# A change to a kernel

A Trainium2 kernel in Tile for eight cores. Each change is traced through the code before it is run; then its result is given, and at the end why.

## The inputs

From the reference program:

~~~python
kernel_name = 'mk_perceiver_d1_seqx_r4_5c6122'
~~~

The reference program's inputs, by name, type and shape, before any split over the cores:

~~~text
x: bfloat16 [8, 64, 256]
ctx_1024: bfloat16 [8, 1601, 256]
L0_xattn_Wq: bfloat16 [256, 256]
L0_xattn_bq: bfloat16 [256]
L0_xattn_Wk: bfloat16 [256, 256]
L0_xattn_bk: bfloat16 [256]
L0_xattn_Wv: bfloat16 [256, 256]
L0_xattn_bv: bfloat16 [256]
L0_xattn_Wo: bfloat16 [256, 256]
L0_xattn_bo: bfloat16 [256]
L0_attn_key: bfloat16 [4, 512, 256]
L0_attn_value: bfloat16 [4, 512, 256]
L0_attn_in_proj_weight: bfloat16 [768, 256]
L0_attn_out_proj_weight: bfloat16 [256, 256]
L0_ffn_Wg: bfloat16 [256, 8]
L0_ffn_bg: bfloat16 [8]
L0_ffn_W1: bfloat16 [8, 256, 1024]
L0_ffn_b1: bfloat16 [8, 1024]
L0_ffn_W2: bfloat16 [8, 1024, 256]
L0_ffn_b2: bfloat16 [8, 256]
~~~

## The kernel

This version passes the check below.

~~~python
from concourse import mybir
from concourse.libnrt import PhysicalAddress, get_dma_mask_from_physical, logical_to_physical_core_id
BF = mybir.dt.bfloat16
F32 = mybir.dt.float32
ACT = mybir.ActivationFunctionType
ALU = mybir.AluOpType
AX = mybir.AxisListType
NCH = 13
GROUPS = ([0], [1, 2, 3], [4], [5, 6], [7], [8], [9, 10], [11, 12])
VGROUPS = ([0], [1, 2], [3, 4], [5, 6], [7, 8], [9, 10], [11, 12])
def input_shard_spec():
    b = (("core_a", "core_b", "hbm"), None, None)
    return {"x": b, "ctx_1024": b}
def kernel(tc, ins, outs):
    nc = tc.nc
    out = outs[0]
    with (
        tc.sbuf_pool(name="const", bufs=1) as cp,
        tc.sbuf_pool(name="big", bufs=1) as bp,
        tc.sbuf_pool(name="work", bufs=3) as wp,
        tc.psum_pool(name="ps", bufs=1) as psum,
    ):
        body(tc, nc, ins, out, cp, bp, wp, psum)
def kp_of(ch):
    return 128 if ch < 12 else 65
def body(tc, nc, ins, out, cp, bp, wp, psum):
    V, S, P, T, D = nc.vector, nc.scalar, nc.gpsimd, nc.tensor, nc.sync
    order = tc.manual_schedule(engines={T.engine, V.engine, S.engine, P.engine})
    order.__enter__()
    wz = cp.tile([128, 128], BF, name="wz")
    V.memset(wz[:], 0.0)
    bqk = cp.tile([128, 2, 256], BF, name="bqk")
    V.memset(bqk[:], 0.0)
    ident = cp.tile([128, 128], BF, name="ident")
    V.memset(ident[:], 0.0)
    ones = cp.tile([128, 128], BF, name="ones")
    V.memset(ones[:], 1.0)
    bmask = cp.tile([128, 8, 64], BF, name="bmask")
    V.memset(bmask[:], 0.25)
    eps = cp.tile([128, 1], F32, name="eps")
    V.memset(eps[:], 1e-5)
    va, va_t = {}, {}
    for sub in VGROUPS:
        t = bp.tile([128, 2, 16, 17], BF, name=f"va{sub[0]}")
        V.memset(t[:, :, :, 16:17], 1.0)
        va_t[sub[0]] = t
        for i, ch in enumerate(sub):
            va[ch] = t[:, i]
    b2 = cp.tile([128, 256], BF, name="b2")
    V.memset(b2[:], 0.0)
    b1 = cp.tile([128, 8, 128], BF, name="b1")
    V.memset(b1[:], 0.0)
    def load_t(name, ap):
        t = bp.tile([128, 2, ap.shape[0]], BF, name=name)
        D.dma_start_transpose(out=t[:], in_=ap)
        return t
    x_sb = bp.tile([64, 256], BF, name="x_sb")
    D.dma_start(out=x_sb[:], in_=ins["x"][0])
    wk = bp.tile([128, 2, 256], BF, name="wk")
    P.dma_start(out=wk[:], in_=ins["L0_xattn_Wk"].rearrange("(c p) i -> p c i", p=128))
    wq = bp.tile([128, 2, 256], BF, name="wq")
    S.dma_start(out=wq[:], in_=ins["L0_xattn_Wq"].rearrange("(c p) i -> p c i", p=128))
    P.affine_select(out=ident[:], in_=ident[:], compare_op=ALU.not_equal, fill=1.0, base=0,
                    pattern=[[-1, 128]], channel_multiplier=1)
    P.dma_start(out=bqk[0:1, 0].rearrange("o (j a d) -> o j a d", a=2, d=16), in_=ins["L0_xattn_bq"].rearrange("(o a j d) -> o j a d", o=1, a=2, d=16))
    P.dma_start(out=bqk[0:1, 1].rearrange("o (j a d) -> o j a d", a=2, d=16), in_=ins["L0_xattn_bk"].rearrange("(o a j d) -> o j a d", o=1, a=2, d=16))
    bv = cp.tile([128, 256], BF, name="bv")
    P.dma_start(out=bv[:], in_=ins["L0_xattn_bv"].rearrange("(o d) -> o d", o=1).to_broadcast([128, 256]))
    S.preload_act_table_set("natural_log_exp_and_others")
    cin = ins["ctx_1024"][0]
    ctxT = {}
    lateT = {}
    ctxT[0] = load_t("ctxT0", cin[0:512])
    wvT = load_t("wvT", ins["L0_xattn_Wv"][:, :])
    ctxT[4] = load_t("ctxT4", cin[512:1024])
    ctxT[8] = bp.tile([128, 2, 592], BF, name="ctxT8")
    D.dma_start_transpose(out=ctxT[8][:, :, 0:576], in_=cin[1024:1600])
    with nc.allow_non_contiguous_dma(reason="the last key, transposed"):
        D.dma_start(out=ctxT[8][:, :, 576:577], in_=cin[1600:1601].rearrange("o (k p) -> p k o", p=128))
    w1, w2 = [], []
    def load_w1(e):
        a = bp.tile([128, 2, 1024], BF, name=f"w1_{e}")
        D.dma_start(out=a[:], in_=ins["L0_ffn_W1"][e].rearrange("(k p) h -> p k h", p=128))
        w1.append(a)
    def load_w2(e):
        a = bp.tile([128, 8, 256], BF, name=f"w2_{e}")
        D.dma_start(out=a[:], in_=ins["L0_ffn_W2"][e].rearrange("(j p) d -> p j d", p=128))
        w2.append(a)
    lateT["woT"] = load_t("woT", ins["L0_xattn_Wo"][:, :])
    load_w1(0)
    load_w2(0)
    wiT = load_t("wiT", ins["L0_attn_in_proj_weight"][:, :])
    load_w1(1)
    load_w2(1)
    lateT["wo2T"] = load_t("wo2T", ins["L0_attn_out_proj_weight"][:, :])
    for load in (load_w1, load_w2):
        for e in range(2, 8):
            load(e)
    P.affine_select(out=bmask[:], in_=bmask[:], compare_op=ALU.is_ge, fill=0.0, base=0,
                    pattern=[[-16, 8], [0, 64]], channel_multiplier=1)
    P.affine_select(out=bmask[:], in_=bmask[:], compare_op=ALU.is_ge, fill=0.0, base=15,
                    pattern=[[16, 8], [0, 64]], channel_multiplier=-1)
    rings = {"s": ["s0", "s1", "s2", "s3"], "m": ["m0", "m1", "m2"]}
    state = {"first": True, "safe": False}
    chk = cp.tile([128, 2, 8], F32, name="chk")
    def bank(dtype=F32, cols=512):
        tag = rings["m"].pop(0)
        rings["m"].append(tag)
        return psum.tile([128, cols], dtype, tag=tag, name="mbank")
    def copy(eng, o, i):
        if eng is S:
            S.activation(o, i, ACT.Copy)
        else:
            eng.tensor_copy(o, i)
    def transpose_w(src, name, engs):
        dst = bp.tile([128, 2, 256], BF, name=name)
        def part(k):
            ps = bank(BF, 256)
            for c in range(2):
                T.transpose(ps[:, c * 128:(c + 1) * 128], src[:, c, k * 128:(k + 1) * 128], ident[:])
            copy(engs[k], dst[:, k].rearrange("p (j a d) -> p a j d", a=2, d=16), ps[:].rearrange("p (a j d) -> p a j d", a=2, d=16))
        return dst, part
    def warm(n, dst=None):
        if state["safe"]:
            return
        if dst is None:
            ps = bank(F32, 128)
            for _ in range(n):
                T.matmul(ps[:], wz[:], wz[:], start=True, stop=True)
        else:
            for _ in range(n):
                T.matmul(dst[:, 0:128], wz[:], wz[:], start=False, stop=False, skip_group_check=True)
    def stats(xin):
        st = wp.tile([64, 6], F32, tag="st", name="st")
        V.bn_stats(st[:], xin)
        mv = wp.tile([64, 2], F32, tag="mv", name="mv")
        V.bn_aggr(mv[:], st[:])
        lv = wp.tile([64, 1], F32, tag="lv", name="lv")
        S.activation(lv[:], mv[:, 1:2], ACT.Ln, bias=eps[0:64])
        rs = wp.tile([64, 1], F32, tag="rs", name="rs")
        S.activation(rs[:], lv[:], ACT.Exp, scale=-0.5)
        xc = wp.tile([64, 256], BF, tag="xc", name="xc")
        V.tensor_scalar(xc[:], xin, mv[:, 0:1], None, op0=ALU.subtract)
        dg = wp.tile([64, 64], BF, tag="dg", name="dg")
        V.tensor_scalar(dg[:], ident[0:64, 0:64], rs[:], None, op0=ALU.mult)
        return xc, dg
    def xpose(xc_dg, name, dup=False, dst=None, split=False):
        xc, dg = xc_dg
        ps = bank(F32, 128)
        pv = ps[:].rearrange("p (k t) -> p k t", k=2)
        for k in range(2):
            T.matmul(pv[:, k], xc[:, k * 128:(k + 1) * 128], dg[:], start=True, stop=True)
        xT = bp.tile([128, 2, 64], BF, name=name)[:] if dst is None else dst
        if split:
            for k in range(2):
                V.tensor_copy(xT[:, k], pv[:, k])
        else:
            V.tensor_copy(xT, pv)
        if not dup:
            return xT
        xd = bp.tile([128, 2, 2, 64], BF, name=name + "d")
        S.activation(xd[:], pv.unsqueeze(2).to_broadcast([128, 2, 2, 64]), ACT.Copy)
        return xT, xd
    def attend_out(a, which, wT, X, before):
        V.reciprocal(chk[:, which], a[:, :, 0, 16])
        oz = []
        for i in range(2):
            o = wp.tile([128, 8, 16], BF, tag="oz", name="oz")
            V.tensor_tensor(o[:], a[:, :, i, 0:16], chk[:, which].unsqueeze(2).to_broadcast([128, 8, 16]), op=ALU.mult)
            oz.append(o)
        before()
        for i in range(2):
            ps = bank(F32, 64)
            T.matmul(ps[:], oz[i][:].rearrange("p j d -> p (j d)"), ident[:, 64 * i:64 * i + 64], start=True, stop=True)
            copy((S, V)[i], oT[i][:, 0:64], ps[:])
        if X is None:
            X = psum.tile([128, 512], F32, tag="acc", name="X")
            T.matmul(X[:, 256:512], i2[:], xbo[:], start=True, stop=False, skip_group_check=True)
        for i in range(2):
            T.matmul(X[:, 256:512], oT[i][:], wT[:, i], start=False, stop=False, skip_group_check=True)
        return X
    KT, KTg = {}, {}
    def keysT(ch, k, n):
        g = min(ch // 4 * 4, 8)
        return ctxT[g][:, k, (ch - g) * 128:(ch - g) * 128 + n]
    acc = psum.tile([128, 8, 2, 17], F32, tag="acc", name="acc")
    def next_s():
        tag = rings["s"].pop(0)
        rings["s"].append(tag)
        return psum.tile([128, 512], F32, tag=tag, name="s")
    bkf = cp.tile([128, 2], F32, name="bkf")
    def note(chs, c, t):
        KTg[chs[0], c] = t
        for i, ch in enumerate(chs):
            KT[ch, c] = t[:, 128 * i:128 * i + kp_of(ch)]
    def g_keys2(chs):
        n = sum(kp_of(ch) for ch in chs)
        ps = bank(F32, 2 * n)
        pv = ps[:].rearrange("p (c n) -> p c n", c=2)
        for c in range(2):
            for k in range(2):
                T.matmul(pv[:, c], wkT[:, k, c * 128:(c + 1) * 128], keysT(chs[0], k, n), start=(k == 0), stop=(k == 1))
        t = bp.tile([128, 2, n], BF, name=f"KT{chs[0]}")
        V.tensor_tensor(t[:], pv, bkf[:].unsqueeze(2).to_broadcast([128, 2, n]), op=ALU.add)
        for c in range(2):
            note(chs, c, t[:, c])
    def g_keys(chs, c, eng, ps=None, wait=False):
        n = sum(kp_of(c) for c in chs)
        ps = bank() if ps is None else ps
        for k in range(2):
            T.matmul(ps[:, 0:n], wkT[:, k, c * 128:(c + 1) * 128], keysT(chs[0], k, n), start=(k == 0), stop=(k == 1))
        t = bp.tile([128, n], BF, name=f"KT{chs[0]}_{c}")
        note(chs, c, t[:])
        def evacuate():
            if eng is S:
                S.activation(t[:], ps[:, 0:n], ACT.Identity, bias=bkf[:, c:c + 1])
            else:
                V.tensor_tensor(t[:], ps[:, 0:n], bkf[:, c:c + 1].to_broadcast([128, n]), op=ALU.add)
        if wait:
            return evacuate
        evacuate()
    def g_values(sub):
        ps = bank()
        pv = ps[:].rearrange("p (j h d) -> p j h d", j=2, d=16)
        for j, ch in enumerate(sub):
            for k in range(2):
                T.matmul(ps[0:kp_of(ch), j * 256:(j + 1) * 256], keysT(ch, k, kp_of(ch)), wvT[:, k], start=(k == 0), stop=(k == 1))
        for j, n in ((0, 1), (1, 1)) if sub[-1] == 12 else ((0, len(sub)),):
            kp = kp_of(sub[j])
            V.tensor_tensor(va_t[sub[0]][0:kp, j:j + n, :, 0:16], pv[0:kp, j:j + n],
                            bv[0:kp].rearrange("p (h d) -> p h d", d=16).unsqueeze(1).to_broadcast([kp, n, 16, 16]), op=ALU.add)
    def score(ch, c, dm=None):
        kp = kp_of(ch)
        ps = next_s()
        T.matmul(ps[0:kp], KT[ch, c], qblk[c][:].rearrange("p h q -> p (h q)"), start=True, stop=(dm is None))
        if dm is not None:
            T.matmul(ps[0:kp], ones[:, 0:kp], dm[:].rearrange("p g q -> p (g q)"), start=False, stop=True)
        pt = wp.tile([128, 512], BF, tag="pt", bufs=26, name="pt")
        S.activation(pt[0:kp], ps[0:kp], ACT.Exp)
        return pt
    def score_pair(ch):
        kp = kp_of(ch)
        ps = [next_s() for _ in range(2)]
        for c in range(2):
            for i in range(2):
                rows = slice(64 * i, 64 * i + 64)
                T.matmul(ps[i][0:kp, 256 * c:256 * c + 256], KT[ch, c][rows],
                         qblk[c][rows, 4 * i:4 * i + 4].rearrange("p h q -> p (h q)"), start=True, stop=True)
        pts = []
        for i in range(2):
            pt = wp.tile([128, 512], BF, tag="pt", bufs=26, name="pt")
            S.activation(pt[0:kp], ps[i][0:kp], ACT.Exp)
            pts.append(pt)
        return pts
    def pv_pair(acc, ch, pts):
        kp = kp_of(ch)
        for i in range(2):
            for c in range(2):
                for pp in range(2):
                    g = 4 * c + 2 * i + pp
                    T.matmul(acc[:, g].rearrange("p i e -> p (i e)"), pts[i][0:kp, 256 * c + 128 * pp:256 * c + 128 * pp + 128],
                             va[ch][0:kp].rearrange("p (i j) e -> p j i e", i=2)[:, g],
                             start=False, stop=(ch == 12), skip_group_check=True)
    def pv_acc(acc, ch, c, pt):
        kp = kp_of(ch)
        for pp in range(4):
            g = c * 4 + pp
            T.matmul(acc[:, g].rearrange("p i e -> p (i e)"), pt[0:kp, pp * 128:(pp + 1) * 128],
                     va[ch][0:kp].rearrange("p (i j) e -> p j i e", i=2)[:, g],
                     start=state["first"], stop=(ch == 12), skip_group_check=True)
            state["first"] = False
    G = GROUPS
    warm(25)
    seen = cp.tile([1, 2], BF, name="seen")
    V.tensor_copy(seen[:, 0:1], ident[0:1, 0:1])
    xn1 = stats(x_sb[:])
    rings["m"] += ["s3", "s2"]
    wqT, part_q = transpose_w(wq, "wqT", (S, V))
    wkT, part_k = transpose_w(wk, "wkT", (S, V))
    part_q(0)
    part_q(1)
    part_k(0)
    xn1T = xpose(xn1, "xn1T")
    part_k(1)
    rings["m"].remove("s3")
    rings["m"].remove("s2")
    psb = bank(F32, 2)
    for c in range(2):
        T.matmul(psb[:, c:c + 1], bqk[:, 1, c * 128:(c + 1) * 128], ones[:, 0:1], start=True, stop=True)
    S.activation(bkf[:], psb[:], ACT.Copy)
    psq = bank(F32, 128)
    pqv = psq[:].rearrange("p (c t) -> p c t", c=2)
    for c in range(2):
        T.matmul(pqv[:, c], bqk[:, 0, c * 128:(c + 1) * 128], ones[:, 0:64], start=True, stop=False)
        for k in range(2):
            T.matmul(pqv[:, c], wqT[:, k, c * 128:(c + 1) * 128], xn1T[:, k], start=False, stop=(k == 1))
    qT = bp.tile([128, 2, 64], BF, name="qT")
    V.tensor_copy(seen[:, 1:2], bmask[0:1, 0, 0:1])
    copy(V, qT[:], pqv)
    evac = [g_keys(G[0], c, S, next_s(), True) for c in range(2)]
    evac[0]()
    evac[1]()
    g_keys(G[1], 0, S, next_s())
    qblk = []
    for c in range(2):
        qb = bp.tile([128, 8, 64], BF, name=f"qblk{c}")
        V.tensor_tensor(qb[:], qT[:, c].unsqueeze(1).to_broadcast([128, 8, 64]), bmask[:], op=ALU.mult)
        qblk.append(qb)
    g_keys(G[1], 1, V, next_s())
    xbo = bp.tile([128, 256], BF, name="xbo")
    P.dma_start(out=xbo[0:64], in_=ins["x"][0])
    P.dma_start(out=xbo[64:128], in_=ins["L0_xattn_bo"].rearrange("(o d) -> o d", o=1).to_broadcast([64, 256]))
    wg = cp.tile([128, 2, 8], BF, name="wg")
    P.dma_start(out=wg[:], in_=ins["L0_ffn_Wg"].rearrange("(c p) e -> p c e", p=128))
    bg = cp.tile([128, 8], BF, name="bg")
    P.memset(bg[:], 0.0)
    P.dma_start(out=bg[0:1], in_=ins["L0_ffn_bg"].rearrange("(o d) -> o d", o=1))
    P.dma_start(out=b1[0:8], in_=ins["L0_ffn_b1"].rearrange("e (j p) -> j e p", p=128))
    P.dma_start(out=b2[0:8], in_=ins["L0_ffn_b2"][:, :])
    pmask = cp.tile([128, 2, 64], BF, name="pmask")
    P.tensor_tensor(pmask[:], bmask[:, 0:2], bmask[:, 2:4], op=ALU.add)
    P.tensor_tensor(pmask[:], pmask[:], bmask[:, 4:6], op=ALU.add)
    P.tensor_tensor(pmask[:], pmask[:], bmask[:, 6:8], op=ALU.add)
    i2 = cp.tile([128, 128], BF, name="i2")
    P.memset(i2[:, 64:128], 0.0)
    P.tensor_tensor(i2[:, 0:64], ident[:, 0:64], ident[:, 64:128], op=ALU.add)
    wiT2 = bp.tile([128, 2, 2, 256], BF, name="wiT2")
    cmask = cp.tile([64, 2, 64], BF, name="cmask")
    P.memset(cmask[:], 0.0)
    P.affine_select(out=cmask[:], in_=cmask[:], compare_op=ALU.is_ge, fill=-1e30, base=0,
                    pattern=[[0, 2], [1, 64]], channel_multiplier=-1)
    blk8 = cp.tile([128, 8, 64], BF, name="blk8")
    P.memset(blk8[:], 0.0)
    P.affine_select(out=blk8[:], in_=blk8[:], compare_op=ALU.not_equal, fill=1.0, base=0,
                    pattern=[[-1, 8], [0, 64]], channel_multiplier=1)
    sel8 = cp.tile([128, 8, 128], BF, name="sel8")
    P.memset(sel8[:], 0.0)
    P.affine_select(out=sel8[:], in_=sel8[:], compare_op=ALU.not_equal, fill=1.0, base=0,
                    pattern=[[-1, 8], [0, 128]], channel_multiplier=1)
    oT = []
    for i in range(2):
        oT.append(bp.tile([128, 128], BF, name=f"oT{i}"))
        P.memset(oT[i][:, 64:128], 0.0)
    hgs = []
    for i in range(8):
        hgs.append(bp.tile([128, 576], BF, name=f"hg{i}"))
        P.memset(hgs[i][:, 512:576], 0.0)
    yT = bp.tile([128, 192], BF, name="yT")
    P.memset(yT[:, 128:192], 0.0)
    xn3T = bp.tile([128, 192], BF, name="xn3T")
    P.memset(xn3T[:, 128:192], 0.0)
    gt = cp.tile([128, 128], BF, name="gt")
    P.memset(gt[:], 0.0)
    v2 = bp.tile([128, 2, 8, 17], BF, name="v2")
    P.memset(v2[:], 0.0)
    P.memset(v2[0:64, :, 0:4, 16:17], 1.0)
    P.memset(v2[64:128, :, 4:8, 16:17], 1.0)
    for i in range(2):
        for k in range(2):
            P.tensor_copy(wiT2[:, i, k].rearrange("p (j a d) -> p a j d", a=2, d=16),
                          wiT[:, k, 256 * i:256 * i + 256].rearrange("p (a j d) -> p a j d", a=2, d=16))
    pts = {}
    def K(*chs):
        return lambda: g_keys2(chs)
    def Vp(*sub):
        return lambda: g_values(sub)
    def PV(*chs):
        return lambda: [pv_pair(acc, ch, pts[ch]) for ch in chs]
    def PV0():
        for c, pt in first:
            pv_acc(acc, 0, c, pt)
    rings["s"].insert(0, "m2")
    rings["m"].remove("m2")
    first = [(0, score(0, 0))]
    g_values([0])
    first.append((1, score(0, 1)))
    g_keys2([4])
    for batch, work in (
        ([1, 2], [Vp(1, 2), K(5, 6), PV0]),
        ([3, 4], [K(7), Vp(3, 4), PV(1)]),
        ([5, 6], [K(8), K(9, 10), PV(2)]),
        ([7, 8], [Vp(5, 6), K(11, 12), PV(3)]),
        ([9, 10], [Vp(7, 8), Vp(9, 10), PV(4)]),
        ([11, 12], [PV(5), Vp(11, 12), PV(6, 7, 8, 9, 10, 11, 12)]),
    ):
        for ch in batch:
            pts[ch] = score_pair(ch)
        for f in work:
            f()
    rings["s"].remove("m2")
    rings["m"].append("m2")
    def masks():
        s2 = [next_s() for _ in range(4)]
        for c in range(2):
            for g in range(4):
                T.matmul(s2[g][64 * c:64 * c + 64, 0:128], ident[0:64, 0:64], cmask[:].rearrange("p h k -> p (h k)"),
                         start=True, stop=False, skip_group_check=True)
        return s2
    s2 = masks()
    X = attend_out(acc, 0, lateT["woT"], None, lambda: warm(5, s2[3][:, 256:384]))
    psc = bank(F32, 16)
    for e in range(6, 8):
        T.matmul(psc[:, 8 * e - 48:8 * e - 40], b1[:, e], ident[:, 0:8], start=True, stop=True)
    b1c = cp.tile([128, 2, 8], F32, name="b1c")
    S.activation(b1c[:].rearrange("p e j -> p (e j)"), psc[:], ACT.Copy)
    parts = (range(1, 4), range(4, 8))
    every = [bp.tile([64, len(part), 256], BF, name=f"every{part[0]}") for part in parts]
    for t in every:
        P.memset(t[:], 0.0)
    mine = bp.tile([64, 256], BF, name="mine")
    def rest(X, s2):
        warm(21, s2[3][:, 256:384])
        xn2T, xn2d = xpose(stats(X[0:64, 256:512]), "xn2T", True)
        warm(6, s2[3][:, 256:384])
        psq = bank(F32, 128)
        pq = psq[:].rearrange("p (c t) -> p c t", c=2)
        psk = bank(F32, 128)
        pk = psk[:].rearrange("p (c t) -> p c t", c=2)
        for i, o in enumerate((pq, pk)):
            for c in range(2):
                for k in range(2):
                    T.matmul(o[:, c], wiT2[:, i, k, c * 128:(c + 1) * 128], xn2T[:, k], start=(k == 0), stop=(k == 1))
        psv = bank(F32, 256)
        for k in range(2):
            T.matmul(psv[:], xn2d[:, k].rearrange("p i t -> p (i t)"), wiT[:, k, 512:768], start=(k == 0), stop=(k == 1))
        qb2 = wp.tile([128, 2, 2, 64], BF, name="qb2")
        V.tensor_tensor(qb2[:], pq.unsqueeze(2).to_broadcast([128, 2, 2, 64]), pmask[:].unsqueeze(1).to_broadcast([128, 2, 2, 64]), op=ALU.mult)
        kT2 = wp.tile([128, 2, 64], BF, name="kT2")
        S.activation(kT2[:], pk, ACT.Copy)
        if state["safe"]:
            nm = wp.tile([128, 8], F32, name="nm")
            for c in range(2):
                for g in range(4):
                    ps = bank(F32, 64)
                    T.matmul(ps[:], cmask[:].rearrange("p h q -> p (h q)"), ident[0:64, 0:64], start=True, stop=False)
                    T.matmul(ps[:], qb2[32 * g:32 * g + 32, c].rearrange("p a q -> p (a q)"), kT2[32 * g:32 * g + 32, c],
                             start=False, stop=True)
                    i = 4 * c + g
                    V.tensor_reduce(nm[:, i:i + 1], ps[:], axis=AX.X, op=ALU.max, negate=True)
                    dm = wp.tile([128, 128], BF, tag="dm2", name="dm2")
                    V.tensor_scalar(dm[:], ident[:], nm[:, i:i + 1], None, op0=ALU.mult)
                    T.matmul(s2[g][64 * c:64 * c + 64, 0:128], ones[:, 0:64], dm[:], start=False, stop=False, skip_group_check=True)
        for g in range(4):
            for c in range(2):
                T.matmul(s2[g][64 * c:64 * c + 64, 0:128], kT2[32 * g:32 * g + 32, c],
                         qb2[32 * g:32 * g + 32, c].rearrange("p a q -> p (a q)"), start=False, stop=True, skip_group_check=True)
        warm(6)
        pvv = psv[:].rearrange("p (a j d) -> p a j d", a=2, d=16)
        V.tensor_copy(v2[0:64, :, 0:4, 0:16], pvv[0:64, :, 0:4])
        V.tensor_copy(v2[64:128, :, 4:8, 0:16], pvv[64:128, :, 4:8])
        acc2 = bank(F32, 272)[:].rearrange("p (j a e) -> p j a e", a=2, e=17)
        for g in range(4):
            p2 = wp.tile([128, 128], BF, tag="p2", bufs=4, name="p2")
            S.activation(p2[:], s2[g][:, 0:128], ACT.Exp)
            for c in range(2):
                T.matmul(acc2[:, 4 * c + g].rearrange("p a e -> p (a e)"), p2[:], v2[:, :, 4 * c + g], start=True, stop=True)
        hbanks = {}
        def bias(e, ps):
            hbanks[e] = ps
            T.matmul(ps[:], b1[:, e], blk8[:].rearrange("p j t -> p (j t)"), start=True, stop=False, skip_group_check=True)
        def meanwhile():
            bias(0, next_s())
            bias(1, next_s())
            warm(3, hbanks[1])
        attend_out(acc2, 1, lateT["wo2T"], X, meanwhile)
        if not state["safe"]:
            good = wp.tile([128, 2, 2, 8], BF, name="good")
            P.tensor_scalar(good[:, 0], chk[:], 2.0 ** 60, None, op0=ALU.is_le)
            P.tensor_scalar(good[:, 1], chk[:], 2.0 ** -60, None, op0=ALU.is_ge)
            flag = cp.tile([1, 1], mybir.dt.int32, name="flag")
        bias(2, next_s())
        bias(3, next_s())
        bias(4, bank())
        bias(5, bank())
        held = rings["m"][1:]
        del rings["m"][1:]
        if not state["safe"]:
            psf = bank(F32, 32)
            T.matmul(psf[:], ones[:], good[:].rearrange("p a b h -> p (a b h)"), start=True, stop=True)
        warm(6, hbanks[5])
        st3 = stats(X[0:64, 256:512])
        if not state["safe"]:
            mn = wp.tile([1, 1], F32, name="mn")
            V.tensor_reduce(mn[:], psf[0:1], axis=AX.X, op=ALU.min)
            V.tensor_scalar(flag[:], mn[:], 127.5, None, op0=ALU.is_lt)
        x3 = xpose(st3, "x3", dst=xn3T[:, 0:128].rearrange("p (k t) -> p k t", k=2), split=True)
        def up(e, jk=[(j, k) for j in range(8) for k in range(2)]):
            biased = e in hbanks
            if not biased:
                hbanks[e] = next_s()
            ps = hbanks[e]
            for j, k in jk:
                T.matmul(ps[:, j * 64:(j + 1) * 64], w1[e][:, k, j * 128:(j + 1) * 128], x3[:, k],
                         start=(not biased and k == 0), stop=(k == 1), skip_group_check=True)
        def gelu(e):
            h = wp.tile([128, 8, 64], BF, tag="h", bufs=4, name="h")
            S.activation(h[:].rearrange("p j t -> p (j t)"), hbanks[e][:], ACT.Gelu)
            hg = hgs[e]
            V.tensor_tensor(hg[:, 0:512].rearrange("p (j t) -> p j t", j=8), h[:], gb[:, e].unsqueeze(1).to_broadcast([128, 8, 64]), op=ALU.mult)
            return hg
        def late_bias(e):
            hb = wp.tile([128, 8, 64], F32, tag="hb", bufs=2, name="hb")
            V.tensor_tensor(hb[:], hbanks[e][:].rearrange("p (j t) -> p j t", j=8), b1c[:, e - 6].unsqueeze(2).to_broadcast([128, 8, 64]), op=ALU.add)
            hbanks[e] = hb[:].rearrange("p j t -> p (j t)")
        def down(e, hg, n=8):
            for j in range(n):
                for c in range(2):
                    T.matmul(yps[c], w2[e][:, j, c * 128:(c + 1) * 128], hg[:, j * 64:(j + 1) * 64],
                             start=False, stop=(e == 7 and j == n - 1), skip_group_check=True)
        warm(5, hbanks[5])
        up(0, [(j, 0) for j in range(8)])
        psl = bank(F32, 8)
        T.matmul(psl[:], ones[:], bg[:], start=True, stop=False)
        for k in range(2):
            T.matmul(psl[:], xn3T[:, 64 * k:64 * k + 128], wg[:, k], start=False, stop=(k == 1))
        up(0, [(j, 1) for j in range(8)])
        up(1)
        m8 = wp.tile([64, 8], F32, name="m8")
        V.max(m8[:], psl[0:64])
        nm1 = wp.tile([64, 1], F32, name="nm1")
        V.tensor_scalar(nm1[:], m8[:, 0:1], -1.0, None, op0=ALU.mult)
        ex = wp.tile([64, 8], F32, name="ex")
        sm = wp.tile([64, 1], F32, name="sm")
        S.activation(ex[:], psl[0:64], ACT.Exp, bias=nm1[:], accum_out=sm[:])
        sel = wp.tile([64, 8], F32, name="sel")
        V.tensor_scalar(sel[:], psl[0:64], m8[:, 1:2], None, op0=ALU.is_ge)
        V.reciprocal(sm[:], sm[:])
        V.scalar_tensor_tensor(gt[0:64, 0:8], ex[:], sm[:], sel[:], op0=ALU.mult, op1=ALU.mult)
        up(2)
        psgt = bank(F32, 64)
        T.matmul(psgt[:], gt[:], ident[:, 0:64], start=True, stop=True)
        gT = wp.tile([128, 64], BF, name="gT")
        V.tensor_copy(gT[:], psgt[:])
        up(3)
        psg = bank(F32, 512)
        for e in range(8):
            T.matmul(psg[:, e * 64:(e + 1) * 64], sel8[:, e], gT[:], start=True, stop=True)
        gb = wp.tile([128, 8, 64], BF, name="gb")
        psgv = psg[:].rearrange("p (e t) -> p e t", e=8)
        V.tensor_copy(gb[:, 0:2], psgv[:, 0:2])
        up(4)
        up(5)
        hg = {0: gelu(0), 1: gelu(1)}
        yb = next_s()
        yps = [yb[:, 0:64], yb[:, 64:128]]
        for c in range(2):
            T.matmul(yps[c], b2[:, c * 128:(c + 1) * 128], gT[:], start=(c == 0), stop=False, skip_group_check=True)
        V.tensor_copy(gb[:, 2:8], psgv[:, 2:8])
        down(0, hg[0])
        down(1, hg[1])
        for e in range(2, 5):
            hg[e] = gelu(e)
        up(6)
        late_bias(6)
        hg[5] = gelu(5)
        down(2, hg[2])
        up(7)
        late_bias(7)
        for e in range(6, 8):
            hg[e] = gelu(e)
        for e in range(3, 7):
            down(e, hg[e])
        hg = hg[7]
        down(7, hg, 4)
        copy(S, yT[:, 0:128], yb[:, 0:128])
        for j in range(4, 8):
            T.matmul(X[:, 256:512], hg[:, j * 64:j * 64 + 128], w2[7][:, j], start=False, stop=False, skip_group_check=True)
        for c in range(2):
            T.matmul(X[:, 256 + c * 128:384 + c * 128], yT[:, 64 * c:64 * c + 128], ident[:], start=False, stop=(c == 1), skip_group_check=True)
        if not state["safe"]:
            state["unsafe"] = nc.values_load(flag[:], min_val=0, max_val=1)
        copy(S, mine[:], X[0:64, 256:512])
        rings["m"] += held
    rest(X, s2)
    order.__exit__(None, None, None)
    def cross_safe():
        dms = []
        for c in range(2):
            mx = wp.tile([128, 4, len(GROUPS)], F32, tag="mx", name="mx")
            for gi, chs in enumerate(GROUPS):
                n = sum(kp_of(ch) for ch in chs)
                for pp in range(4):
                    ps = bank()
                    T.matmul(ps[:, 0:n], qblk[c][:, 2 * pp:2 * pp + 2].rearrange("p h q -> p (h q)"), KTg[chs[0], c], start=True, stop=True)
                    V.tensor_reduce(mx[:, pp, gi:gi + 1], ps[:, 0:n], axis=AX.X, op=ALU.max)
            nm = wp.tile([128, 4], F32, tag="nmx", name="nmx")
            V.tensor_reduce(nm[:], mx[:], axis=AX.X, op=ALU.max, negate=True)
            dm = bp.tile([128, 4, 128], BF, name=f"dm{c}")
            for pp in range(4):
                V.tensor_scalar(dm[:, pp], ident[:], nm[:, pp:pp + 1], None, op0=ALU.mult)
            dms.append(dm)
        acc = psum.tile([128, 8, 2, 17], F32, tag="acc", name="acc3")
        state["first"] = True
        for ch in range(NCH):
            for c in range(2):
                pv_acc(acc, ch, c, score(ch, c, dms[c]))
        return attend_out(acc, 0, lateT["woT"], None, lambda: None)
    state["safe"] = True
    with tc.If(state["unsafe"], preferred_fallthrough_block=False):
        rest(cross_safe(), masks())
    with tc.collective(replica_groups=[list(range(8))], shared_outs=[t[:] for t in every], sems=2) as cc:
        for arm in tc.SwitchCoreId([P.engine]):
            first = arm.logical - arm.logical % 8
            chip = [PhysicalAddress.from_phys(logical_to_physical_core_id(first + k, arm.node_id_4), node_id=arm.node_id_4) for k in range(8)]
            masks = [get_dma_mask_from_physical(pa.phys, chip[0].phys) for pa in chip]
            rank = arm.logical % 8
            if rank == 0:
                cc.wait_entry_barrier(synchronizes=[t[:] for t in every])
            for part, t, recv in zip(parts, every, cc.sems):
                if rank == 0:
                    cc.wait_inc(recv, sum(masks[k].bit_count() for k in part), acquire=[t[:]])
                elif rank in part:
                    cc.remote_dma(t[:, rank - part[0]], mine[:], remote_sem=recv, pid=chip[0].pnc, routing_id=chip[0].rid, dma_engine_mask=masks[rank])
    D.dma_start(out=out[0], in_=mine[:])
    for part, t, eng in zip(parts, every, (P, D)):
        eng.dma_start(out=out[part[0]:part[-1] + 1].rearrange("r p f -> p r f"), in_=t[:])
~~~

## The check

Each version is built for the chip and then run in the instruction-level simulator with its race detector on. The run must end, and the outputs must be finite and agree with the reference within bounds. A version can fail by a data race, a semaphore race, a deadlock, NaN or inf, wrong values, a read of memory that it has not written, or a refusal by the build. The simulator fills memory that was never written with NaN and refuses most reads of bytes that still belong to an earlier tile. Tile gives a tile its slot at its first write; tiles of one tag take their slots in the order in which the code first writes them, while other ready work may be reordered; a deadlock over slots is found when the kernel is built.

## Change 1, to the kernel above

~~~diff
--- before.py
+++ after.py
@@ -133,12 +133,13 @@
     def stats(xin):
         st = wp.tile([64, 6], F32, tag="st", name="st")
         V.bn_stats(st[:], xin)
+        mvp = bank(F32, 4)
+        V.bn_aggr(mvp[0:64, 0:2], st[:])
         mv = wp.tile([64, 2], F32, tag="mv", name="mv")
         V.bn_aggr(mv[:], st[:])
-        lv = wp.tile([64, 1], F32, tag="lv", name="lv")
-        S.activation(lv[:], mv[:, 1:2], ACT.Ln, bias=eps[0:64])
+        S.activation(mvp[0:64, 2:3], mvp[0:64, 1:2], ACT.Ln, bias=eps[0:64])
         rs = wp.tile([64, 1], F32, tag="rs", name="rs")
-        S.activation(rs[:], lv[:], ACT.Exp, scale=-0.5)
+        S.activation(rs[:], mvp[0:64, 2:3], ACT.Exp, scale=-0.5)
         xc = wp.tile([64, 256], BF, tag="xc", name="xc")
         V.tensor_scalar(xc[:], xin, mv[:, 0:1], None, op0=ALU.subtract)
         dg = wp.tile([64, 64], BF, tag="dg", name="dg")
~~~

### Trace

1. The diff has one hunk, inside `stats`.
 - It adds `mvp = bank(F32, 4)`, one PSUM tile from ring "m", written by `V.bn_aggr(mvp[0:64, 0:2], st[:])`.
 - It keeps `mv` in SBUF.
 - It drops the SBUF tile `lv`. `Ln` now reads `mvp` column 1 and writes column 2, and `Exp` reads column 2.
 - `stats` runs three times on the main path: on `x_sb`, on `X` at the start of `rest`, and as `st3`. The safe branch calls `rest` again.

2. Operand legality. VectorE and ScalarE may both read and write PSUM, and the Trainium skill's PSUM page requires written elements to be 4 bytes wide; `mvp` is F32. The tile is 16 bytes per partition, within one 2 KiB bank. Columns 0 and 1 are written by `bn_aggr` and column 2 by `Ln` before `Exp` reads it; column 3 is never read. Nothing unwritten is read, and the numbers are the same fp32 values.

3. Is there a bank conflict between V and S on `mvp`? V writes it once; its next instruction, `V.bn_aggr(mv[:], st[:])`, writes SBUF. `Ln` depends on V's write and `Exp` on `Ln`, so the dependency tracking orders the only two engines involved.

4. First call. Ring m begins as [m0, m1, m2]. `warm(25)` takes m0, `mvp` takes m1, leaving [m2, m0, m1]. After `rings["m"] += ["s3", "s2"]`, `part_q(0)` gets m2, `part_q(1)` m0, `part_k(0)` m1, `xpose` s3 and `part_k(1)` s2. Only `part_k(0)` meets `mvp`'s slot: its transposes wait for the `Exp` that makes `rs`. That `Exp` needs only V's and S's earlier work, so no cycle forms. After the two removals the ring is [m2, m0, m1]; `psb` takes m2 and `psq` m0, leaving [m1, m2, m0].

5. Up to the second call. Removing m2 leaves [m1, m0]. `g_values([0])` and `g_keys2([4])` take two, and the batches take eleven more (K five-six, seven, eight, nine-ten, eleven-twelve, and six Vp), thirteen in all. The ring ends as [m0, m1], then m2 is appended. `attend_out` takes m0 and m1, and `psc` takes m2, leaving [m0, m1, m2].

6. Second call. `mvp` takes m0. The earlier m0 tile is the `ps` that `copy` moved into `oT[0]`, and `X` depends on that copy, so it is already read. `xpose` takes m1, `psq` m2, `psk` m0, `psv` m1, `warm(6)` m2 and `acc2` m0; the two `ps` tiles in `attend_out` take m1 and m2. `psk` needs `mvp` free, which `Exp` gives before `dg` and `xpose`. This call closes.

7. Third call. `bias(4, bank())` takes m0 and `bias(5, bank())` takes m1, leaving [m2, m0, m1]. Then `held = rings["m"][1:]` and `del rings["m"][1:]` leave only [m2]. `psf = bank(F32, 32)` takes m2 and PE writes it. `st3 = stats(X[0:64, 256:512])` now calls `bank`, and `mvp` is m2 too, in a pool with `bufs=1`.

8. Who frees `psf`? Its only reader is `V.tensor_reduce(mn[:], psf[0:1], axis=AX.X, op=ALU.min)`, written after the `stats` call. The write `V.bn_aggr(mvp[0:64, 0:2], st[:])` must wait for `psf`'s release, and that release depends on every accessor of `psf`, this reduce included. Before the change `stats` took no bank; the next m2 user was `xpose`, after the reduce.

9. Could V run the reduce first? `tc.manual_schedule(engines={T.engine, V.engine, S.engine, P.engine})` is open until `order.__exit__`, after `rest`, and names V. The schedule's body is not printed; as named, it holds V in written order. Then `bn_aggr` stands ahead of the reduce on the same engine and waits for it: a cycle of one engine and one slot. `state["safe"]` is False on this pass, so `psf` does exist.

10. The safe branch is not the trouble: there `psf` is not allocated, so its third `stats` meets no such holder, and the `xpose` after it follows `mvp`'s readers.

11. Weighing: operands, values and the first two calls hold. The third call asks for slot m2 while `psf` still holds it and its sole reader is queued behind on VectorE. This is met at build time, before any data could go wrong. The forecast is a deadlock over the PSUM slot; the remaining chance rests on the builder being free to move the reduce ahead.

Verdict before the run: it deadlocks (chance of passing: 4 in 100).

### Result

The version deadlocked.

~~~text
concourse.bass_interp.DeadlockException: Deadlock detected!
Tile mbank_870 (needed by I-871, InstBNStatsAggregate from kernel.py::137) is waiting for a slot of tag 'm2' of pool 'ps' (bufs=1); all of that tag's slots are held by mbank_860.
If the tiles on a line above must be live at the same time, raise bufs= for their tag or give some of them another tag.
Core 0, ins I-873, InstBNStatsAggregate from kernel.py::139 deadlocked waiting for instruction I-871, InstBNStatsAggregate from kernel.py::137 to start in instruction I-873
Core 0, ins I-874, InstActivation from kernel.py::140 deadlocked waiting for instruction I-871, InstBNStatsAggregate from kernel.py::137 to complete in instruction I-874
Core 0, ins I-876, InstActivation from kernel.py::142 deadlocked waiting for instruction I-871, InstBNStatsAggregate from kernel.py::137 to complete in instruction I-876
Core 0, ins I-876, InstActivation from kernel.py::142 deadlocked waiting for instruction I-874, InstActivation from kernel.py::140 to complete in instruction I-876
Core 0, ins I-878, InstTensorScalarPtr from kernel.py::144 deadlocked waiting for instruction I-873, InstBNStatsAggregate from kernel.py::139 to complete in instruction I-878
Core 0, ins I-880, InstTensorScalarPtr from kernel.py::146 deadlocked waiting for instruction I-876, InstActivation from kernel.py::142 to complete in instruction I-880
Core 0, ins I-880, InstTensorScalarPtr from kernel.py::146 deadlocked waiting for instruction I-878, InstTensorScalarPtr from kernel.py::144 to start in instruction I-880
Core 0, ins I-882, InstTensorReduce from kernel.py::485 deadlocked waiting for instruction I-880, InstTensorScalarPtr from kernel.py::146 to start in instruction I-882
Core 0, ins I-883, InstTensorScalarPtr from kernel.py::486 deadlocked waiting for instruction I-882, InstTensorReduce from kernel.py::485 to complete in instruction I-883
Core 0, ins I-885, InstMatmult from concourse/kernel
~~~

## Trying a fix

Steps 7 to 9 found it: mbank_870 is the third call's mvp, mbank_860 is psf in slot m2, and I-882 is psf's reduce, queued on VectorE behind I-871. The repair must write both readings of psf's result before stats takes the bank; moving st3 does that.

~~~diff
--- before.py
+++ after.py
@@ -480,9 +480,9 @@
             T.matmul(psf[:], ones[:], good[:].rearrange("p a b h -> p (a b h)"), start=True, stop=True)
         warm(6, hbanks[5])
-        st3 = stats(X[0:64, 256:512])
         if not state["safe"]:
             mn = wp.tile([1, 1], F32, name="mn")
             V.tensor_reduce(mn[:], psf[0:1], axis=AX.X, op=ALU.min)
             V.tensor_scalar(flag[:], mn[:], 127.5, None, op0=ALU.is_lt)
+        st3 = stats(X[0:64, 256:512])
         x3 = xpose(st3, "x3", dst=xn3T[:, 0:128].rearrange("p (k t) -> p k t", k=2), split=True)
         def up(e, jk=[(j, k) for j in range(8) for k in range(2)]):
~~~

The reduce needs only psf's matmul, whose inputs come earlier, so it frees m2 before mvp's write. The xpose tile then waits for the last Exp, which dg needs anyway. No tile or bank is added. The remaining risk is a second fault hidden by the deadlock, in the rotated banks of the safe branch or in bn_aggr's write to PSUM; the traced rotations show no cycle, so a pass is expected. Chance of passing: 90 in 100.

The patched version passed the check.

The run confirms that with the reduce written before the third `stats`, the slot cycle is gone; the patched version was not run on a chip. The patch cures the fault and keeps the change whole. It gives up letting the third `bn_stats` go ahead of the reduce. Writing `psf`'s bank, matmul and reduce after `stats` would be another repair, which was not run. "both readings of psf's result" is false: only the reduce reads `psf`, so only it had to come before `stats`; the flag reads `mn`.

## Why change 1 failed

The rule that decides the case is that VectorE keeps its written order here, so a first write that waits for a slot also holds back the slot's reader written after it. It comes from the message, whose chain on VectorE waits for earlier instructions to start. The original escaped because `stats` took no bank: the next request for `psf`'s tag, in `xpose`, came after the reduce. That tag was m0 there, because the two earlier `stats` calls took no bank either.

On a chip. The build stops while the instructions are being ordered, so no program exists and nothing reaches a chip.

The trace in hindsight. Steps 7 to 9 decided it, and recounting gives the same numbers: thirteen takes in step 5, `[m0, m1, m2]` before the two bias banks, and m2 for both `psf` and `mvp`.

One sentence of step 8 is false: before the change, the next user of m2 was not the `xpose` after the reduce. With no bank taken in the two earlier `stats` calls, `bias(4, bank())` takes m2, `bias(5, bank())` takes m1, and the ring is cut to m0, so `psf` and then `xpose` take m0. The point it served holds, since the next user of `psf`'s tag still came after the reduce.

Step 9 rested on `manual_schedule`, whose body is not printed; the message settles that doubt. Step 10 speaks of the safe branch's "third `stats`", but `rest` calls `stats` twice, so the call meant is the second one there, `st3`. The message did not show that branch; the patched version, which contains it, passed the check. No second fault showed.

To carry over. When a helper starts taking a tile from a rotating tag ring, work out the ring at every call site, especially where tags are withheld. On an engine kept in written order, check that every access there to the slot's earlier tile, read or write, is written before the new first write, and that no access to it on another engine depends on that write, directly or through an engine's written order.
